# A change to a kernel

A Trainium2 kernel in Tile. Each change is traced through the code before it is run; then its result is given, and at the end why.

## The inputs

From the reference program:

~~~python
kernel_name = 'mk_adj_resnorm_d2_adj_1024_1dfe27'
def setup_inputs(seed: int = 0):
    np.random.seed(seed)
    _w = jnp.asarray
    def _rec_inputs():
        import jax
        import jax.numpy as jnp
        _gk = jax.random.key(seed)
        x = 7.22e-05 + 1 * jax.random.normal(jax.random.fold_in(_gk, 1), (2708, 1024), jnp.float32)
        _a = jax.random.bernoulli(jax.random.fold_in(_gk, 2), 0.00295421, (2708, 2708))
        _a = jnp.logical_or(_a, jnp.swapaxes(_a, -1, -2))
        _a = jnp.logical_or(_a, jnp.eye(2708, dtype=bool))
        adj = _a.astype(jnp.int32)
        return x, adj
    x, adj = _rec_inputs()
    def _L0_gnn_setup():
        import jax, jax.numpy as jnp
        import numpy as np
        N, D, O = (8192, 1024, 1024)
        key = jax.random.key(seed)
        ks = jax.random.split(key, 6)
        s = 1.0 / np.sqrt(D)
        x = jax.random.normal(ks[0], (N, D), dtype=jnp.float32)
        adj = jax.random.randint(ks[1], (N, N), 0, 2, dtype=jnp.int32)
        Wf = jax.random.normal(ks[2], (D, D), dtype=jnp.float32) * s
        Wg = jax.random.normal(ks[3], (D, D), dtype=jnp.float32) * s
        W = jax.random.normal(ks[4], (D, O), dtype=jnp.float32) * s
        bf = jnp.zeros((D,), dtype=jnp.float32)
        bg = jnp.zeros((D,), dtype=jnp.float32)
        bW = jnp.zeros((O,), dtype=jnp.float32)
        return {'x': x, 'adj': adj, 'Wf': Wf, 'bf': bf, 'Wg': Wg, 'bg': bg, 'W': W, 'bW': bW}
    _L0_gnn_all = _L0_gnn_setup()
    _L0_gnn_in = {k: v for k, v in _L0_gnn_all.items() if k in ('Wf', 'bf', 'Wg', 'bg', 'W', 'bW', )}
    del _L0_gnn_all
    def _L1_gnn_setup():
        import jax, jax.numpy as jnp
        import numpy as np
        N = 8192
        F_IN = 1024
        F_OUT = 1024
        ALPHA = 0.2
        NEG_INF = -9000000000000000.0
        key = jax.random.key(seed)
        k0, k1, k2, k3, k4 = jax.random.split(key, 5)
        input = jax.random.normal(k0, (N, F_IN), dtype=jnp.float32)
        W = jax.random.normal(k1, (F_IN, F_OUT), dtype=jnp.float32) * np.sqrt(2.0 / (F_IN + F_OUT)).astype(np.float32)
        a1 = jax.random.normal(k2, (F_OUT, 1), dtype=jnp.float32) * 0.05
        a2 = jax.random.normal(k3, (F_OUT, 1), dtype=jnp.float32) * 0.05
        adj = jax.random.randint(k4, (N, N), 0, 2, dtype=jnp.int32)
        return {'input': input, 'adj': adj, 'W': W, 'a1': a1, 'a2': a2}
    _L1_gnn_all = _L1_gnn_setup()
    _L1_gnn_in = {k: v for k, v in _L1_gnn_all.items() if k in ('W', 'a1', 'a2', )}
    del _L1_gnn_all
    return {
        "x": x,
        "adj": adj,
        "L0_gnn_Wf": _L0_gnn_in["Wf"],
        "L0_gnn_bf": _L0_gnn_in["bf"],
        "L0_gnn_Wg": _L0_gnn_in["Wg"],
        "L0_gnn_bg": _L0_gnn_in["bg"],
        "L0_gnn_W": _L0_gnn_in["W"],
        "L0_gnn_bW": _L0_gnn_in["bW"],
        "L1_gnn_W": _L1_gnn_in["W"],
        "L1_gnn_a1": _L1_gnn_in["a1"],
        "L1_gnn_a2": _L1_gnn_in["a2"],
    }
~~~

## The kernel

This version passes the check below. Parts that the changes do not touch are left out, as marked.

~~~python
from contextlib import ExitStack
import concourse.bass as bass
import concourse.tile as tile
from concourse import mybir
from concourse.masks import make_identity
from concourse._compat import with_exitstack
F32 = mybir.dt.float32
BF16 = mybir.dt.bfloat16
I32 = mybir.dt.int32
AF = mybir.ActivationFunctionType
ALU = mybir.AluOpType
AX = mybir.AxisListType
# ... lines 13 to 21 left out
        last = n - 128 * (nb - 1 - k) - 112 * k
# ... lines 23 to 25 left out
CAP = 40
NONE = 8192
# ... lines 28 to 45 left out
        self.tc, self.engine, self.last = tc, engine, None
# ... lines 47 to 80 left out
def listed_path(ctx, tc, x, adj, Wf, bf, Wg, bg, W, bW, W1, a1, a2, out):
    nc = tc.nc
    P = 128
    N, D = x.shape
    KC = D // P
    H = D // 512
    TW = D + 4
    NB = (N + P - 1) // P
    nsize = [min(P, N - P * b) for b in range(NB)]
    NG = (N + 31) // 32
    nrows = [32] + [P] * (NB - 1)
    valid = [N - 32 * (NG - 1)] + [P] * (NB - 1)
    start = [0] + [valid[0] + P * b for b in range(NB - 1)]
    groups = [[0]] + [list(range(g, g + 4)) for g in range(1, NG, 4)]
    QT = CAP // 4
    Q = 4
    assert len(TILES) == NG == 4 * NB - 3 and max(TILES) <= QT
    R0, R1 = 20, 33
    covers = lambda r: next(g for g in range(1, NG + 1, 4) if sum(TILES[:g]) >= r)
    NSL0 = covers(R1)
    pe, dve, act, pool, sp = (InOrder(tc, e) for e in (nc.tensor, nc.vector, nc.scalar, nc.gpsimd, nc.sync))
    const = ctx.enter_context(tc.tile_pool(name="const", bufs=1))
    small = ctx.enter_context(tc.tile_pool(name="small", bufs=3))
    dram = ctx.enter_context(tc.tile_pool(name="dram", bufs=1, space=bass.MemoryType.DRAM))
    ps_t = ctx.enter_context(tc.tile_pool(name="ps_t", bufs=2, space=bass.MemoryType.PSUM))
    ps_m = ctx.enter_context(tc.tile_pool(name="ps_m", bufs=2, space=bass.MemoryType.PSUM))
    ps_s = ctx.enter_context(tc.tile_pool(name="ps_s", bufs=1, space=bass.MemoryType.PSUM))
    LD = dram.tile([N * Q, QT], I32, name="LD")
# ... lines 109 to 148 stand in the diff
            in_offset=bass.IndirectOffsetOnAxis(ap=idx, axis=0), bounds_check=rows - 1, oob_is_err=False)
    wm = ctx.enter_context(tc.tile_pool(name="wm", bufs=1))
    M = wm.tile([P, KC, D], F32, name="M")
# ... lines 152 to 197 stand in the diff
            at = 0
            for n, a, b in BLOCKS:
                for k, (g0, g1) in ((0, a), (2, b)):
                    if g1 == g0 + 1:
                        nc.gpsimd.iota(h[:, at:at + n, k:k + 2], pattern=[[2, n], [1, 2]], base=g0,
                                       channel_multiplier=0, allow_small_or_imprecise_dtypes=True)
                    else:
# ... lines 205 to 212 stand in the diff
                    nc.gpsimd.tensor_copy(t, rest)
                    nc.gpsimd.dma_start(dst[i:i + 1], t)
                    if i < 2:
# ... lines 216 to 222 stand in the diff
                order += [(Wf, k)] + ([(Wg, k)] if k >= 4 else [])
            order += [(W1, k) for k in range(KC)]
            loaded = []
            def load_weights(upto):
                while len(loaded) < min(upto, len(order)):
                    w, k = order[len(loaded)]
                    t = stage.tile([P, D], F32, name="rows")
                    act.dma_start(t, w[k * P:(k + 1) * P, :])
                    loaded.append(t)
            at = iter(range(len(order)))
            def turned(dst):
                n = next(at)
                load_weights(n + 3)
                t = loaded[n]
                for k0 in range(0, KC, 4):
                    pt = ps_t.tile([P, 4, P], F32, name="pt")
# ... lines 239 to 352 stand in the diff
                    if r + 1 < CAP // 8:
                        nc.vector.match_replace(flat[:n], top, flat[:n], 0.0)
                j2 = cands.tile([P, CAP], F32, name="j2")
                nc.vector.tensor_scalar(j2[:n], L[:n, b, :], 0.0, 0.0, op0=ALU.is_gt, op1=ALU.add,
                                        accum_out=cnt[:n, b:b + 1])
# ... lines 358 to 440 stand in the diff
            pt = ps_t.tile([P, 4, P], F32, name="pt")
            at = slice(64, 64 + n) if halves and k0 and n < P else slice(0, n)
            for k in range(4):
                pe.transpose(pt[:, k, :n], rows[at, (k0 + k) * P:(k0 + k + 1) * P], ident[at, at])
            pts.append(pt)
        yield
        for k0, pt in zip(range(0, KC, 4), pts):
            if halves and k0 and n == P:
                for a, b in ((0, 64), (64, 0)):
                    act.copy(dst[:, k0:k0 + 4, a:a + 64], pt[:, :, b:b + 64])
            else:
                act.copy(dst[:, k0:k0 + 4, :n], pt[:, :, :n])
    def product(n, xT, w, row=None):
        pm = ps_m.tile([P, H, 512], F32, name="pm")
# ... lines 455 to 461 left out
    def half_product(pm, h, n, xT, w, row=None):
# ... lines 463 to 466 left out
    def two_products(n, xT, w, row=None):
        halves = [ps_m.tile([P, H, 512], F32, name="pm") for h in range(H)]
# ... lines 469 to 474 left out
    def split_product(xT, w, parts, row=None, pm=None):
        pm = ps_m.tile([P, H, 512], F32, name="pm") if pm is None else pm
        for h in range(H):
            c = slice(h * 512, (h + 1) * 512)
            if row is not None:
                pe.matmul(pm[:32, h, :], pick[:, row:row + 1].to_broadcast([P, 32]), rows3[:, c], start=True, stop=False)
            for k in range(KC // Q):
                for p in range(Q):
                    i = p * KC // Q + k
                    pe.matmul(pm[32 * p:32 * p + 32, h, :], xT[:, i, :32], w[:, i, c],
                              start=(k == 0 and (row is None or p > 0)), stop=(k + 1 == KC // Q))
        yield
        act.copy(parts, flat(pm))
        yield
        pm = ps_m.tile([P, H, 512], F32, name="pm")
        for h in range(H):
            pe.matmul(pm[:, h, :], rep, parts[:, h * 512:(h + 1) * 512], start=True, stop=True)
        return pm
# ... lines 493 to 498 left out
    flat = lambda pm: pm.rearrange("p h d -> p (h d)")
# ... lines 500 to 516 left out
        for _ in range(3):
# ... lines 518 to 595 left out
                pt = ps_t.tile([P, 4, P], F32, name="pt")
# ... lines 597 to 635 left out
    def masked(u, ks=None):
# ... lines 637 to 641 left out
    class Halves(Layer):
        def soft(self, u, ks):
            k0, n = ks[0], len(ks)
            sc, shape = u.sc[:, k0:k0 + n, :], [P, n, u.T]
# ... lines 646 to 676 left out
        def sums(self, u, po, ks):
# ... lines 678 to 696 left out
        def out(self, u, po, ks, y):
            for rows in self.spans(ks):
                act.activation(y[rows], po[rows], AF.Copy, scale=u.ri[ks[0]][rows])
        def turn(self, y, ks, dst):
            pts = []
            for rows in self.spans(ks):
                pts.append(ps_t.tile([P, 4, P], F32, name="pt"))
                for c in range(4):
                    pe.transpose(pts[-1][:, c, rows], y[rows, c * P:(c + 1) * P], ident[rows, rows])
            yield
            n = 32 * len(ks)
            for h in range(H):
                act.copy(dst[:, 4 * h:4 * h + 4, 32 * ks[0]:32 * ks[0] + n], pts[h % len(pts)][:, :, 64 * h:64 * h + n])
    def load_lists(b):
        for g in groups[b]:
            gather(pool, SL[:, g, :], LD[:, :], idq[:, g:g + 1], N * Q)
    def spread(v, n, name):
        qd = small.tile([P, Q], F32, name=name)
# ... lines 715 to 723 stand in the diff
        seq = [1, 0, *range(2, NB)]
        units = cut(R0, 2, seq)
        lay = Layer(units, [ring], D, x, stp)
        xb, q, qd, F, Fr, xTs, yTs, Wp, y, Z = ({} for _ in range(10))
        def load_x(b):
            xb[b] = xp.tile([P, D], F32, name="xb") if b > 0 else zs[:, :D]
            gather(pool, xb[b][:nrows[b]], x, ids[:nrows[b], b:b + 1])
        def dot(a, v, n, col):
            j = jp.tile([P, D], BF16, name="j")
            dve.scalar_tensor_tensor(j[:n], a, 1.0, v[:n], op0=ALU.mult, op1=ALU.mult, accum_out=col)
        def q_dot(b):
            n = nrows[b]
            qs = small.tile([P, 1], F32, name="qs")
            dot(xb[b][:n], rb, n, qs[:n])
# ... lines 738 to 740 left out
            pt = ps_t.tile([P, 4, P], F32, name="pt")
# ... lines 742 to 745 left out
        def x_turn(b):
            xTs[b] = tp.tile([P, KC, P], F32, name="xT")
            for _ in turn(xb[b], nrows[b], xTs[b]):
                pass
        def f_product(b):
            F[b] = product(nrows[b], xTs.pop(b), M, 0)
        def replicate(b, k):
            Fr[b, k] = frp.tile([P, D], F32, name="Fr")
# ... lines 754 to 767 left out
        def close(b):
            n, m, z = nrows[b], valid[b], Z.pop(b)
            pm = Wp.pop(b)
            def add(h):
# ... lines 772 to 775 left out
            steps = norm(z, n, None if b + 1 < NB else add)
# ... lines 777 to 782 left out
            dot(z[:n, :D], u2b, n, z[:n, D:D + 1])
            dot(z[:n, :D], u1b, n, f1[:n, b:b + 1])
            yield
            if z is not zs:
                pool.memset(z[:, D + 1:], 0.0)
            scatter(T1[:, :], ids[:m, b:b + 1], z[:m])
        def first_gathers(g0, g1):
            at = lay.first[g0]
            dve.tensor_scalar(SL0[:, at:at + g1 - g0], SL[:, g0:g1, :], float(N - 1), None, op0=ALU.min)
            lay.gathers()
        load_x(1)
        load_x(0)
        load_lists(1)
        load_lists(0)
        q_dot(1)
        q_dot(0)
# ... lines 799 to 804 stand in the diff
        lay.most = len(units[0].tiles)
        lay.gathers()
# ... lines 807 to 837 stand in the diff
        f_product(2)
        spread2 = q_spread(2)
# ... lines 840 to 845 stand in the diff
        for g in range(5, max(g for _, g, _ in lay.order[:lay.count]) + 1, 4):
            first_gathers(g, g + 4)
        soft(units[0])
        for _ in spread2:
            pass
        closing, loaded = iter(()), 3
        for k, u in enumerate(units):
            nxt = units[k + 1] if k + 1 < len(units) else None
# ... lines 854 to 857 left out
            po = ps_s.tile([P, H, 512], F32, name="po")
            y[b] = yp.tile([P, D], F32, name="y")
# ... lines 860 to 890 left out
                    Wp[back] = whole(split_product(yTs.pop(back)[0], Wt, frp.tile([P, D], F32, name="Fr"), 1))
# ... lines 892 to 903 left out
            yT = tp.tile([P, KC, P], F32, name="xT")
            steps = turn(y[b], nrows[b], yT, halves=True)
# ... lines 906 to 923 left out
        for _ in yTs[b][1]:
            pass
        Wp[b] = two_products(P, yTs.pop(b)[0], Wt, 1)
        for _ in closing:
            pass
        for _ in close(b):
            pass
    with ExitStack() as s1s:
        new_pool = lambda name, bufs: s1s.enter_context(tc.tile_pool(name=name, bufs=bufs))
        tp, yp = (new_pool(n, 2) for n in ("tp1", "yp1"))
# ... lines 934 to 951 left out
        pt = ps_t.tile([P, 4, P], F32, name="pt")
# ... lines 953 to 997 left out
            pt = ps_t.tile([P, 4, P], F32, name="pt")
# ... lines 999 to 1005 left out
        banks = ps_s.tile([P, H, 512], F32, name="po")
# ... lines 1007 to 1009 left out
                pm.append(ps_m.tile([P, H, 512], F32, name="pm"))
# ... lines 1011 to 1019 left out
        for n, (u, ks) in enumerate(parts):
# ... lines 1021 to 1055 left out
        for _ in turn_half(*turning):
            pass
        for _ in closing:
# ... lines 1059 to 1062 left out
        for _ in closing:
            pass
        for _ in close1(b, prod):
# ... lines 1066 to 1083 left out
):
    nc = tc.nc
    P = 128
    N, D = x.shape
    KC = D // P
    H = D // 512
    size = split_nodes(N)
    NB = len(size)
# ... lines 1092 to 1099 left out
    NG = len(groups)
    gw = [sum(size[i] for i in g) for g in groups]
    goff = [off[g[0]] for g in groups]
    const = ctx.enter_context(tc.tile_pool(name="const", bufs=1))
    small = ctx.enter_context(tc.tile_pool(name="small", bufs=2))
    dram = ctx.enter_context(tc.tile_pool(name="dram", bufs=1, space=bass.MemoryType.DRAM))
    ps_m = ctx.enter_context(tc.tile_pool(name="ps_m", bufs=2, space=bass.MemoryType.PSUM))
    ps_t = ctx.enter_context(tc.tile_pool(name="ps_t", bufs=2, space=bass.MemoryType.PSUM))
    ps_o = ctx.enter_context(tc.tile_pool(name="ps_o", bufs=2, space=bass.MemoryType.PSUM))
# ... lines 1109 to 1112 left out
    G = const.tile([P, KC * N], F32, name="G")
    gT = G.rearrange("p (k n) -> p k n", k=KC)
    ident = const.tile([P, P], F32, name="ident")
# ... lines 1116 to 1120 left out
    f1 = const.tile([P, NB], F32, name="f1")
    f2 = const.tile([P, NB], F32, name="f2")
    turn = [0]
# ... lines 1124 to 1131 left out
            pt = ps_t.tile([P, 4, P], F32, name="pt")
# ... lines 1133 to 1135 left out
    with tc.tile_pool(name="wring", bufs=8) as wring, tc.tile_pool(name="bwp", bufs=1) as bwp:
# ... lines 1137 to 1154 left out
                pm = ps_m.tile([P, 512], F32, name="pm")
# ... lines 1156 to 1189 left out
                pm = ps_m.tile([P, 512], F32, name="pm")
# ... lines 1191 to 1200 left out
            po = ps_o.tile([P, H, 512], F32, name="po")
# ... lines 1202 to 1219 left out
        t = att.tile([P, 512], I32, name="adj")
# ... lines 1221 to 1230 left out
        po = ps_o.tile([P, H, 512], F32, name="po")
        def turn_group(q):
            pt = ps_t.tile([P, 4, P], F32, name="pt")
# ... lines 1234 to 1256 left out
        rows = slice(off[i], off[i] + n)
# ... lines 1258 to 1284 left out
            pm = ps_m.tile([P, 512], F32, name="pm")
# ... lines 1286 to 1314 left out
        po = attend(i, hooks)
# ... lines 1316 to 1325 left out
        po = ps_o.tile([P, H, 512], F32, name="po")
# ... lines 1327 to 1335 left out
        pt = ps_t.tile([P, 4, P], F32, name="pt")
# ... lines 1337 to 1356 left out
        po = attend(i, hooks)
# ... lines 1358 to 1361 left out
def kernel(**inputs):
# ... lines 1363 to 1369 left out
    for name in _INS:
        a = _np.ascontiguousarray(inputs[name])
        arrays[f"in_{name}_dram"] = a
        args.append(nc.dram_tensor(f"in_{name}_dram", a.shape, _mybir.dt.from_np(a.dtype), kind="ExternalInput").ap())
    for i, (shape, dtype) in enumerate(_OUTS):
        dt = _mybir.dt.from_np(_np.dtype(dtype))
        args.append(nc.dram_tensor(f"out_{i}_dram", shape, dt, kind="ExternalOutput").ap())
# ... lines 1377 to 1381 left out
~~~

## The check

Each version is built for the chip and then run in the instruction-level simulator with its race detector on. The run must end, and the outputs must be finite and agree with the reference within bounds. A version can fail by a data race, a semaphore race, a deadlock, NaN or inf, wrong values, a read of memory that it has not written, or a refusal by the build. The simulator fills memory that was never written with NaN and refuses most reads of bytes that still belong to an earlier tile. Tile gives a tile its slot at its first write; tiles of one tag take their slots in the order in which the code first writes them, while other ready work may be reordered; a deadlock over slots is found when the kernel is built.

## Change 1, to the kernel above

~~~diff
--- before.py
+++ after.py
@@ -109,40 +109,40 @@
     T1 = dram.tile([N, TW], F32, name="T1")
     X1S = dram.tile([N, D], F32, name="X1S")
     ident = const.tile([P, P], F32, name="ident")
-    make_identity(nc, ident)
     ones = const.tile([P, 1], F32, name="ones")
-    nc.gpsimd.memset(ones, 1.0)
     pick = const.tile([P, 2], BF16, name="pick")
-    nc.gpsimd.memset(pick, 0.0)
-    nc.gpsimd.memset(pick[0:3, 0:1], 1.0)
-    nc.gpsimd.memset(pick[32:35, 1:2], 1.0)
     stack = const.tile([P, 32], F32, name="stack")
     rep = const.tile([P, Q, 32], F32, name="rep")
     quad = const.tile([P, Q], F32, name="quad")
-    nc.gpsimd.memset(quad, 0.0)
-    for q in range(Q):
-        rows = slice(32 * q, 32 * q + 32)
-        nc.gpsimd.tensor_copy(stack[rows], ident[rows, rows])
-        nc.gpsimd.memset(quad[rows, q:q + 1], 1.0)
-    for q in range(Q):
-        nc.gpsimd.tensor_copy(rep[:, q, :], stack)
-    rep = rep.rearrange("p q i -> p (q i)")
     SL = const.tile([P, NG, QT], I32, name="SL")
     SL0 = const.tile([P, NSL0, QT], I32, name="SL0")
     ids = const.tile([P, NB], I32, name="ids")
-    nc.gpsimd.memset(ids[:, 0:1], 0)
     idq = const.tile([P, NG], I32, name="idq")
     flag = const.tile([1, 1], I32, name="flag")
     bad = const.tile([P, 4], F32, name="bad")
     f1 = const.tile([P, NB], F32, name="f1")
-    nc.gpsimd.memset(f1, 0.0)
     s0 = const.tile([P, 1], F32, name="s0")
+    cols = const.tile([P, 4, KC], F32, name="cols")
+    bgc, bfc, ac = cols[:, 0, :], cols[:, 1, :], cols[:, 2:4, :]
     rows3 = const.tile([P, D], BF16, name="rows3")
-    nc.gpsimd.memset(rows3, 0.0)
     c3, b3 = rows3[0:3], rows3[32:35]
     scores = [const.tile([P, Q, QT], F32, name=f"scores{i}") for i in range(2)]
-    for t in scores:
-        nc.gpsimd.memset(t, 0.0)
+    def constants():
+        nc.gpsimd.memset(ones, 1.0)
+        nc.gpsimd.memset(pick, 0.0)
+        nc.gpsimd.memset(pick[0:3, 0:1], 1.0)
+        nc.gpsimd.memset(pick[32:35, 1:2], 1.0)
+        nc.gpsimd.memset(quad, 0.0)
+        for q in range(Q):
+            rows = slice(32 * q, 32 * q + 32)
+            nc.gpsimd.tensor_copy(stack[rows], ident[rows, rows])
+            nc.gpsimd.memset(quad[rows, q:q + 1], 1.0)
+        for q in range(Q):
+            nc.gpsimd.tensor_copy(rep[:, q, :], stack)
+        nc.gpsimd.memset(ids[:, 0:1], 0)
+        nc.gpsimd.memset(f1, 0.0)
+        for t in scores:
+            nc.gpsimd.memset(t, 0.0)
     def gather(engine, dst, table, idx, rows=N):
         engine.indirect_dma_start(
             out=dst, out_offset=None, in_=table,
@@ -152,46 +152,70 @@
     rb = wm.tile([P, D], F32, name="rb")
     u1b = wm.tile([P, D], F32, name="u1b")
     u2b = wm.tile([P, D], F32, name="u2b")
+    s0s = ExitStack()
+    Wt = s0s.enter_context(tc.tile_pool(name="w0", bufs=1, side="right")).tile([P, KC, D], F32, name="Wt")
+    def u_product(h):
+        half = slice(h * 512, (h + 1) * 512)
+        pm = ps_m.tile([P, H, 512], F32, name="pm")
+        for i in range(KC):
+            for j in range(2):
+                pe.matmul(pm[64 * j:64 * j + 64, 0, :], ac[:, j, i:i + 1].to_broadcast([P, 64]),
+                          Wt[:, i, half], start=(i == 0), stop=(i == KC - 1))
+        def take():
+            for j, u in enumerate((u1b, u2b)):
+                mine, other = 64 * j, 64 - 64 * j
+                act.copy(u[mine:mine + 64, half], pm[mine:mine + 64, 0, :])
+                for q in (0, 32):
+                    act.copy(u[other + q:other + q + 32, half], pm[mine + q:mine + q + 32, 0, :])
+        return take
     NSEG, SEG = 20, 136
     NCL = QT + 1
     with tc.tile_pool(name="pre", bufs=1) as pre:
         iota = pre.tile([P, N], F32, name="iota")
         nc.gpsimd.iota(iota, pattern=[[-1, N]], base=NONE, channel_multiplier=0,
                        allow_small_or_imprecise_dtypes=True)
+        PART = 5 * SEG
+        last = N - P * (NB - 1)
+        assert last <= 32 and Q * PART >= N
+        far = pre.tile([P, 1], F32, name="far")
+        for q in range(Q):
+            nc.gpsimd.memset(far[32 * q:32 * q + 32], -float(PART * q))
+        make_identity(nc, ident)
         L = pre.tile([P, NB, CAP], F32, name="L")
         PL = pre.tile([P, NB, Q, QT], I32, name="PL")
         tot = pre.tile([P, NB], F32, name="tot")
+        tot2 = pre.tile([P, 1], F32, name="tot2")
         cnt = pre.tile([P, NB], F32, name="cnt")
         cls = pre.tile([P, NB], F32, name="cls")
         for t in (tot, cnt, cls):
             nc.vector.memset(t, -1.0)
         nc.vector.memset(L[:, NB - 1, :], 0.0)
+        nc.vector.memset(rows3, 0.0)
         none = pre.tile([P, 1], F32, name="none")
         nc.gpsimd.memset(none, float(NONE))
-        def ramp(name, count, step, base, dtype=F32, part=0):
-            t = pre.tile([P, count], dtype, name=name)
-            nc.gpsimd.iota(t, pattern=[[step, count]], base=base, channel_multiplier=part,
-                           allow_small_or_imprecise_dtypes=True)
-            return t
-        fours = ramp("fours", QT, 4, 0)
-        classes = ramp("classes", NCL, 1, 0)
-        lows = ramp("lows", 32, 1, 0)
+        fours = pre.tile([P, QT], F32, name="fours")
+        classes = pre.tile([P, NCL], F32, name="classes")
+        lows = pre.tile([P, 32], F32, name="lows")
         highs = pre.tile([P, NG], F32, name="highs")
-        rows512 = ramp("rows512", NB, 512, 0)
-        part4 = ramp("part4", 1, 0, 0, part=4)
+        rows512 = pre.tile([P, NB], F32, name="rows512")
+        part4 = pre.tile([P, 1], F32, name="part4")
         lower = pre.tile([P, P], BF16, name="lower")
-        nc.gpsimd.memset(lower, 1.0)
-        nc.gpsimd.affine_select(lower, lower, pattern=[[1, P]], compare_op=ALU.is_gt, fill=0.0,
-                                base=0, channel_multiplier=-1)
         early = pre.tile([P, NB, NB], F32, name="early")
-        nc.gpsimd.memset(early, 1.0)
-        nc.gpsimd.affine_select(early, early, pattern=[[1, NB], [-1, NB]], compare_op=ALU.is_gt, fill=0.0,
-                                base=0, channel_multiplier=0)
         onesb = pre.tile([P, P], BF16, name="onesb")
-        nc.gpsimd.memset(onesb, 1.0)
         qcol = pre.tile([P, 1], F32, name="qcol")
-        for q in range(Q):
-            nc.gpsimd.memset(qcol[32 * q:32 * q + 32], float(q))
+        def ramps():
+            for t, step, part in ((fours, 4, 0), (classes, 1, 0), (lows, 1, 0), (rows512, 512, 0), (part4, 0, 4)):
+                nc.gpsimd.iota(t, pattern=[[step, t.shape[1]]], base=0, channel_multiplier=part,
+                               allow_small_or_imprecise_dtypes=True)
+            nc.gpsimd.memset(lower, 1.0)
+            nc.gpsimd.affine_select(lower, lower, pattern=[[1, P]], compare_op=ALU.is_gt, fill=0.0,
+                                    base=0, channel_multiplier=-1)
+            nc.gpsimd.memset(early, 1.0)
+            nc.gpsimd.affine_select(early, early, pattern=[[1, NB], [-1, NB]], compare_op=ALU.is_gt, fill=0.0,
+                                    base=0, channel_multiplier=0)
+            nc.gpsimd.memset(onesb, 1.0)
+            for q in range(Q):
+                nc.gpsimd.memset(qcol[32 * q:32 * q + 32], float(q))
         def fill_highs():
             nc.gpsimd.memset(highs[:, 0:1], float(GROUPS[0]))
             h = highs[:, 1:].rearrange("p (b k) -> p b k", k=4)
@@ -205,8 +229,69 @@
                         for i, g in enumerate((g0, g1)):
                             nc.gpsimd.memset(h[:, at:at + 1, k + i:k + i + 1], float(g))
                 at += n
-        with tc.tile_pool(name="adjp", bufs=3) as adjp, tc.tile_pool(name="cands", bufs=2) as cands, \
-                tc.tile_pool(name="wt", bufs=1) as wt, tc.tile_pool(name="stage", bufs=3) as stage:
+        bc = lambda t, k, shape: t.unsqueeze(k).to_broadcast(shape)
+        def ranks():
+            eq = pre.tile([P, NB, NCL], F32, name="eq")
+            gt = pre.tile([P, NB, NCL], F32, name="gt")
+            nc.vector.tensor_tensor(eq, bc(cls, 2, [P, NB, NCL]), bc(classes, 1, [P, NB, NCL]), op=ALU.is_equal)
+            nc.vector.tensor_tensor(gt, bc(cls, 2, [P, NB, NCL]), bc(classes, 1, [P, NB, NCL]), op=ALU.is_gt)
+            sumb = pre.tile([P, 2, NCL], BF16, name="sumb")
+            with nc.allow_low_precision("sums of up to 22"):
+                nc.vector.tensor_reduce(sumb[:, 0, :], eq.rearrange("p b e -> p e b"), AX.X, ALU.add)
+                nc.vector.tensor_reduce(sumb[:, 1, :], gt.rearrange("p b e -> p e b"), AX.X, ALU.add)
+            pt = ps_t.tile([P, 4, P], F32, name="pt")
+            pe.matmul(pt[:, 0, :NCL], lower, sumb[:, 0, :], start=True, stop=False)
+            pe.matmul(pt[:, 0, :NCL], onesb, sumb[:, 1, :], start=False, stop=True)
+            yield
+            same = pre.tile([P, NB, NB], F32, name="same")
+            nc.vector.tensor_tensor(same, bc(cls, 2, [P, NB, NB]), bc(cls, 1, [P, NB, NB]), op=ALU.is_equal)
+            nc.vector.tensor_mul(same, same, early)
+            rank = pre.tile([P, 2, NB], F32, name="rank")
+            nc.vector.tensor_reduce(rank[:, 0, :], same, AX.X, ALU.add)
+            nc.vector.tensor_tensor(eq, eq, bc(pt[:, 0, :NCL], 1, [P, NB, NCL]), op=ALU.mult)
+            nc.vector.tensor_reduce(rank[:, 1, :], eq, AX.X, ALU.add)
+            ranki = pre.tile([P, NB], I32, name="ranki")
+            nc.vector.tensor_add(ranki, rank[:, 0, :], rank[:, 1, :])
+            hl = pre.tile([P, 2, NB], I32, name="hl")
+            nc.vector.tensor_scalar(hl[:, 0, :], ranki, 5, None, op0=ALU.logical_shift_right)
+            nc.vector.tensor_scalar(hl[:, 1, :], ranki, 31, None, op0=ALU.bitwise_and)
+            hlf = pre.tile([P, 2, NB], F32, name="hlf")
+            nc.vector.tensor_copy(hlf, hl)
+            low = pre.tile([P, NB, 32], F32, name="low")
+            nc.vector.tensor_tensor(low, bc(hlf[:, 1, :], 2, [P, NB, 32]), bc(lows, 1, [P, NB, 32]), op=ALU.is_equal)
+            low4 = pre.tile([P, NB, 2, 32], BF16, name="low4")
+            act.activation(low4[:, :, 0, :], low, AF.Copy, scale=part4)
+            nc.vector.tensor_tensor(low4[:, :, 1, :], low, bc(rows512, 2, [P, NB, 32]), op=ALU.mult)
+            hot = pre.tile([P, NB, NG], BF16, name="hot")
+            for b0, b1 in ((0, NB // 2), (NB // 2, NB)):
+                shape = [P, b1 - b0, NG]
+                nc.vector.tensor_tensor(hot[:, b0:b1], bc(hlf[:, 0, b0:b1], 2, shape), bc(highs, 1, shape),
+                                        op=ALU.is_equal)
+            pt = ps_t.tile([P, 4, P], F32, name="pt")
+            for b in range(NB):
+                n = nsize[b]
+                pe.matmul(pt[:64, 0, :NG], low4[:n, b].rearrange("p j i -> p (j i)"), hot[:n, b, :],
+                                 start=(b == 0), stop=(b == NB - 1))
+            at64 = pre.tile([64, NG], F32, name="at64")
+            nc.vector.tensor_copy(at64, pt[:64, 0, :NG])
+            pt = ps_t.tile([P, 4, P], F32, name="pt")
+            pe.matmul(pt[:, 0, :NG], rep[:64], at64, start=True, stop=True)
+            nc.vector.tensor_scalar(ids[:32, 0:1], pt[:32, 0, 0:1], 0.25, None, op0=ALU.mult)
+            nc.vector.tensor_scalar(idq, pt[:, 0, :NG], qcol, None, op0=ALU.add)
+            for q in range(Q):
+                rows = slice(32 * q, 32 * q + 32)
+                nc.vector.tensor_scalar(ids[rows, 1:], pt[rows, 0, 1:NG].rearrange("p (b g) -> p g b", g=Q)[:, q, :],
+                                        0.25, None, op0=ALU.mult)
+            t = pre.tile([P, NB], F32, name="badt")
+            nc.vector.scalar_tensor_tensor(t, tot, 1.0, cnt, op0=ALU.mult, op1=ALU.not_equal, accum_out=bad[:, 1:2])
+            t = pre.tile([P, NB], F32, name="badu")
+            nc.vector.tensor_scalar(t, cnt, 0.0, 0.0, op0=ALU.is_equal, op1=ALU.add, accum_out=bad[:, 2:3])
+            t = pre.tile([P, NB], F32, name="badv")
+            nc.vector.tensor_scalar(t, L[:, :, 0], float(NONE), 0.0, op0=ALU.is_gt, op1=ALU.add,
+                                    accum_out=bad[:, 3:4])
+            yield
+        with tc.tile_pool(name="cands", bufs=2) as cands, tc.tile_pool(name="stage", bufs=3) as stage, \
+                tc.tile_pool(name="adjp", bufs=3) as adjp, tc.tile_pool(name="wt", bufs=1) as wt:
             def row_parts(rest, dst):
                 for i in range(3):
                     t = pre.tile([1, 512], BF16, name="part", bufs=2)
@@ -216,7 +301,6 @@
                         nxt = pre.tile([1, 512], F32, name="rest", bufs=3)
                         nc.gpsimd.tensor_tensor(nxt, rest, t, op=ALU.subtract)
                         rest = nxt
-            WfT = wt.tile([P, KC, D], F32, name="WfT")
             half_tile = lambda: wt.tile([P, KC, 512], F32, name="halfT", bufs=2)
             order = [(Wg, k) for k in range(4)]
             for k in range(KC):
@@ -239,114 +323,81 @@
                     for i in range(4):
                         pe.transpose(pt[:, i, :], t[:, (k0 + i) * P:(k0 + i + 1) * P], ident)
                     act.copy(dst[:, k0:k0 + 4, :], pt)
+            late, WgT, cut_row, bias_rows = [], {}, {}, []
+            def m_product(k, h):
+                pm = ps_m.tile([P, H, 512], F32, name="pm")
+                for i in range(KC):
+                    if i == KC // 2:
+                        yield 2
+                    pe.matmul(pm[:, 0, :], Wt[:, i, k * P:(k + 1) * P], WgT[h][:, i, :],
+                              start=(i == 0), stop=(i == KC - 1))
+                late.append(lambda: act.copy(M[:, k, h * 512:(h + 1) * 512], pm[:, 0, :]))
+                yield 2
+            def c_product(h):
+                half = slice(h * 512, (h + 1) * 512)
+                pm = ps_m.tile([P, H, 512], F32, name="pm")
+                for i in range(KC):
+                    if i == KC // 2:
+                        yield 2
+                    pe.matmul(pm[0:64, 0, :], bfc[:, i:i + 1].to_broadcast([P, 64]), WgT[h][:, i, :],
+                              start=(i == 0), stop=(i == KC - 1))
+                    pe.matmul(pm[64:128, 0, :], bgc[:, i:i + 1].to_broadcast([P, 64]),
+                              Wt[:, i, half], start=(i == 0), stop=(i == KC - 1))
+                def take():
+                    crow = pre.tile([1, 512], F32, name="rest", bufs=3)
+                    act.copy(crow, pm[0:1, 0, :])
+                    act.copy(rb[64:128, half], pm[64:128, 0, :])
+                    for q in range(2):
+                        act.copy(rb[32 * q:32 * q + 32, half], pm[64 + 32 * q:96 + 32 * q, 0, :])
+                    row_parts(crow, c3[:, half])
+                late.append(take)
+                yield 2
             def weights():
-                late = []
-                def flush():
-                    while late:
-                        late.pop(0)()
-                def m_product(k, h):
-                    pm = ps_m.tile([P, H, 512], F32, name="pm")
-                    for i in range(KC):
-                        pe.matmul(pm[:, 0, :], WfT[:, i, k * P:(k + 1) * P], WgT[h][:, i, :],
-                                  start=(i == 0), stop=(i == KC - 1))
-                    late.append(lambda: act.copy(M[:, k, h * 512:(h + 1) * 512], pm[:, 0, :]))
-                def c_product(h):
-                    half = slice(h * 512, (h + 1) * 512)
-                    pm = ps_m.tile([P, H, 512], F32, name="pm")
-                    for i in range(KC):
-                        pe.matmul(pm[0:64, 0, :], bfc[:, i:i + 1].to_broadcast([P, 64]), WgT[h][:, i, :],
-                                  start=(i == 0), stop=(i == KC - 1))
-                        pe.matmul(pm[64:128, 0, :], bgc[:, i:i + 1].to_broadcast([P, 64]),
-                                  WfT[:, i, half], start=(i == 0), stop=(i == KC - 1))
-                    def take():
-                        crow = pre.tile([1, 512], F32, name="rest", bufs=3)
-                        act.copy(crow, pm[0:1, 0, :])
-                        act.copy(rb[64:128, half], pm[64:128, 0, :])
-                        for q in range(2):
-                            act.copy(rb[32 * q:32 * q + 32, half], pm[64 + 32 * q:96 + 32 * q, 0, :])
-                        row_parts(crow, c3[:, half])
-                    late.append(take)
-                def u_product(h, wT):
-                    half = slice(h * 512, (h + 1) * 512)
-                    pm = ps_m.tile([P, H, 512], F32, name="pm")
-                    for i in range(KC):
-                        for j in range(2):
-                            pe.matmul(pm[64 * j:64 * j + 64, 0, :], ac[:, j, i:i + 1].to_broadcast([P, 64]),
-                                      wT[:, i, :], start=(i == 0), stop=(i == KC - 1))
-                    def take():
-                        for j, u in enumerate((u1b, u2b)):
-                            mine, other = 64 * j, 64 - 64 * j
-                            act.copy(u[mine:mine + 64, half], pm[mine:mine + 64, 0, :])
-                            for q in (0, 32):
-                                act.copy(u[other + q:other + q + 32, half], pm[mine + q:mine + q + 32, 0, :])
-                    late.append(take)
                 four = pre.tile([32, P], F32, name="four")
                 for i, v in enumerate((bg, bf, a1, a2)):
                     act.dma_start(four[8 * i:8 * i + 8], v.rearrange("(k p) -> k p" if i < 2 else "(k p) o -> k (p o)", p=P))
-                cols = pre.tile([P, 4, KC], F32, name="cols")
-                bgc, bfc, ac = cols[:, 0, :], cols[:, 1, :], cols[:, 2:4, :]
-                WgT = {0: half_tile()}
+                WgT[0] = half_tile()
                 for k in range(4):
                     turned(WgT[0][:, :, k * P:(k + 1) * P])
+                    yield 1
                 pt = ps_t.tile([P, 4, P], F32, name="pt")
                 pe.transpose(pt[:, 0, :32], four, ident[:32, :32])
                 act.copy(cols.rearrange("p v k -> p (v k)"), pt[:, 0, :32])
-                yield
                 WgT[1] = half_tile()
                 for k in range(KC):
-                    flush()
-                    turned(WfT[:, :, k * P:(k + 1) * P])
+                    turned(Wt[:, :, k * P:(k + 1) * P])
+                    yield 1
                     if k >= 4:
                         turned(WgT[1][:, :, (k - 4) * P:(k - 3) * P])
-                    m_product(k, 0)
-                    if k in (2, 5):
-                        half = slice(k // 3 * 512, k // 3 * 512 + 512)
-                        brow = pre.tile([1, 512], F32, name="rest", bufs=3)
-                        act.dma_start(brow, bW[half].rearrange("(o d) -> o d", o=1))
-                        row_parts(brow, b3[:, half])
-                    yield
-                flush()
-                c_product(0)
+                        yield 1
+                    yield from m_product(k, 0)
+                for h in range(H):
+                    yield from c_product(h)
                 t = pre.tile([P, KC], F32, name="bfbg")
                 t1 = pre.tile([P, 1], F32, name="bfbg1")
                 nc.vector.scalar_tensor_tensor(t, bfc, 1.0, bgc, op0=ALU.mult, op1=ALU.mult, accum_out=t1)
                 pt = ps_t.tile([P, 4, P], F32, name="pt")
                 pe.matmul(pt[:, 0, 0:1], ones.to_broadcast([P, P]), t1, start=True, stop=True)
                 act.copy(s0, pt[:, 0, 0:1])
-                yield
-                W1T = None
                 for k in range(KC):
-                    flush()
-                    if k >= 4:
-                        W1T = W1T or half_tile()
-                        turned(W1T[:, :, (k - 4) * P:(k - 3) * P])
-                    m_product(k, 1)
-                    yield
-                flush()
-                c_product(1)
-                yield
-                flush()
-                u_product(0, W1T)
-                W1T = half_tile()
-                for k in range(4):
-                    turned(W1T[:, :, k * P:(k + 1) * P])
-                yield
-                flush()
-                u_product(1, W1T)
-                yield
-                flush()
-            def lists(b):
-                n = nsize[b]
-                t = adjp.tile([P, N], I32, name="adj")
-                sp.dma_start(t[:n], adj[b * P:b * P + n, :])
-                k = t.bitcast(F32)
-                act.activation(k[:n], t[:n], AF.Relu, accum_out=tot[:n, b:b + 1])
-                for cut in ([slice(0, 10 * SEG), slice(10 * SEG, N)] if b == 0 else [slice(0, N)]):
-                    nc.gpsimd.tensor_tensor(k[:n, cut], k[:n, cut], iota[:n, cut], op=ALU.mult)
-                cand = cands.tile([P, NSEG, 8], F32, name="cand")
-                for s in range(NSEG):
-                    nc.vector.max(cand[:n, s, :], k[:n, s * SEG:min((s + 1) * SEG, N)])
-                flat = cand.rearrange("p s e -> p (s e)")
+                    yield from m_product(k, 1)
+                    if k == 3:
+                        for h in range(H):
+                            brow = pre.tile([1, 512], F32, name="brow", bufs=2)
+                            act.dma_start(brow, bW[h * 512:(h + 1) * 512].rearrange("(o d) -> o d", o=1))
+                            bias_rows.append(brow)
+                for k in range(KC):
+                    turned(Wt[:, :, k * P:(k + 1) * P])
+                    yield 1
+            steps, spent = weights(), [0]
+            def work(upto):
+                while spent[0] < upto:
+                    old = list(late)
+                    late.clear()
+                    spent[0] += next(steps, upto)
+                    for take in old:
+                        take()
+            def best(b, n, flat):
                 for r in range(CAP // 8):
                     top = L[:n, b, r * 8:(r + 1) * 8]
                     nc.vector.max(top, flat[:n])
@@ -358,83 +409,79 @@
                 j3 = cands.tile([P, QT], F32, name="j3")
                 nc.vector.tensor_scalar(j3[:n], fours[:n], cnt[:n, b:b + 1], 0.0, op0=ALU.is_lt, op1=ALU.add,
                                         accum_out=cls[:n, b:b + 1])
+            def lists(b):
+                t = adjp.tile([P, N], I32, name="adj")
+                k = t.bitcast(F32)
+                cuts = [slice(0, 10 * SEG), slice(10 * SEG, N)] if b == 0 else [slice(0, N)]
+                for c in cuts:
+                    sp.dma_start(t[:, c], adj[b * P:(b + 1) * P, c])
+                for c, total in zip(cuts, (tot[:, b:b + 1], tot2)):
+                    act.activation(k[:, c], t[:, c], AF.Relu, accum_out=total)
+                for c in cuts:
+                    nc.gpsimd.tensor_tensor(k[:, c], k[:, c], iota[:, c], op=ALU.mult)
+                cand = cands.tile([P, NSEG, 8], F32, name="cand")
+                for s in range(NSEG):
+                    nc.vector.max(cand[:, s, :], k[:, s * SEG:min((s + 1) * SEG, N)])
+                best(b, P, cand.rearrange("p s e -> p (s e)"))
+            def short_lists():
+                t = u2b[:, :PART].bitcast(I32)
+                k, iota4 = u2b[:, :PART], u1b[:, :PART]
+                for q in range(Q):
+                    w = min(PART, N - PART * q)
+                    act.dma_start(t[32 * q:32 * q + last, :w], adj[N - last:N, q * PART:q * PART + w])
+                act.activation(iota4, iota[:, :PART], AF.Identity, bias=far)
+                cand4 = cands.tile([P, 5 * 8 + 1], F32, name="cand4", bufs=1)
+                act.activation(k, t, AF.Relu, accum_out=cand4[:, 40:41])
+                nc.gpsimd.tensor_tensor(k, k, iota4, op=ALU.mult)
+                for s in range(5):
+                    nc.vector.max(cand4[:, s * 8:s * 8 + 8], k[:, s * SEG:(s + 1) * SEG])
+                return cand4
+            def short_best(cand4):
+                cand = cands.tile([32, Q * 40], F32, name="cands", bufs=1)
+                tots = cands.tile([32, Q], F32, name="tots", bufs=1)
+                for q in range(Q):
+                    rows = slice(32 * q, 32 * q + last)
+                    sp.dma_start(cand[:last, 40 * q:40 * q + 40], cand4[rows, :40])
+                    sp.dma_start(tots[:last, q:q + 1], cand4[rows, 40:41])
+                return cand, tots
+            def short_end(cand, tots):
+                nc.vector.tensor_reduce(tot[:last, NB - 1:NB], tots[:last], AX.X, ALU.add)
+                best(NB - 1, last, cand)
             def keep_lists(b):
                 n = nsize[b]
                 act.activation(PL[:n, b], L[:n, b].rearrange("p (t q) -> p q t", q=Q), AF.Relu,
                                      scale=-1.0, bias=none[:n])
                 act.dma_start(LD.rearrange("(n q) t -> n (q t)", q=Q)[b * P:b * P + n, :],
                                     PL[:n, b].rearrange("p q t -> p (q t)"))
-            steps = weights()
-            for b in range(NB):
+            nc.vector.memset(u2b[:, :PART], 0.0)
+            cand4 = short_lists()
+            load_weights(1)
+            for b in range(NB - 1):
                 lists(b)
-                if b > 2:
-                    keep_lists(b - 3)
+                if b == 0:
+                    constants()
+                if b == 1:
+                    ramps()
+                if b == 2:
+                    tail = short_best(cand4)
+                if b == 3:
+                    short_end(*tail)
+                    nc.vector.tensor_add(tot[:, 0:1], tot[:, 0:1], tot2)
                 if b == 4:
                     fill_highs()
-                if b > 0:
-                    next(steps, None)
-            for b in range(NB - 3, NB):
+                if b > 3:
+                    keep_lists(b - 4)
+                work(4 * b + 6)
+            for b in (*range(NB - 5, NB - 2), NB - 1, NB - 2):
                 keep_lists(b)
-            for _ in steps:
-                pass
-        bc = lambda t, k, shape: t.unsqueeze(k).to_broadcast(shape)
-        eq = pre.tile([P, NB, NCL], F32, name="eq")
-        gt = pre.tile([P, NB, NCL], F32, name="gt")
-        nc.vector.tensor_tensor(eq, bc(cls, 2, [P, NB, NCL]), bc(classes, 1, [P, NB, NCL]), op=ALU.is_equal)
-        nc.vector.tensor_tensor(gt, bc(cls, 2, [P, NB, NCL]), bc(classes, 1, [P, NB, NCL]), op=ALU.is_gt)
-        sumb = pre.tile([P, 2, NCL], BF16, name="sumb")
-        with nc.allow_low_precision("sums of up to 22"):
-            nc.vector.tensor_reduce(sumb[:, 0, :], eq.rearrange("p b e -> p e b"), AX.X, ALU.add)
-            nc.vector.tensor_reduce(sumb[:, 1, :], gt.rearrange("p b e -> p e b"), AX.X, ALU.add)
-        pt = ps_t.tile([P, 4, P], F32, name="pt")
-        pe.matmul(pt[:, 0, :NCL], lower, sumb[:, 0, :], start=True, stop=False)
-        pe.matmul(pt[:, 0, :NCL], onesb, sumb[:, 1, :], start=False, stop=True)
-        same = pre.tile([P, NB, NB], F32, name="same")
-        nc.vector.tensor_tensor(same, bc(cls, 2, [P, NB, NB]), bc(cls, 1, [P, NB, NB]), op=ALU.is_equal)
-        nc.vector.tensor_mul(same, same, early)
-        rank = pre.tile([P, 2, NB], F32, name="rank")
-        nc.vector.tensor_reduce(rank[:, 0, :], same, AX.X, ALU.add)
-        nc.vector.tensor_tensor(eq, eq, bc(pt[:, 0, :NCL], 1, [P, NB, NCL]), op=ALU.mult)
-        nc.vector.tensor_reduce(rank[:, 1, :], eq, AX.X, ALU.add)
-        ranki = pre.tile([P, NB], I32, name="ranki")
-        nc.vector.tensor_add(ranki, rank[:, 0, :], rank[:, 1, :])
-        hl = pre.tile([P, 2, NB], I32, name="hl")
-        nc.vector.tensor_scalar(hl[:, 0, :], ranki, 5, None, op0=ALU.logical_shift_right)
-        nc.vector.tensor_scalar(hl[:, 1, :], ranki, 31, None, op0=ALU.bitwise_and)
-        hlf = pre.tile([P, 2, NB], F32, name="hlf")
-        nc.vector.tensor_copy(hlf, hl)
-        low = pre.tile([P, NB, 32], F32, name="low")
-        nc.vector.tensor_tensor(low, bc(hlf[:, 1, :], 2, [P, NB, 32]), bc(lows, 1, [P, NB, 32]), op=ALU.is_equal)
-        low4 = pre.tile([P, NB, 2, 32], BF16, name="low4")
-        act.activation(low4[:, :, 0, :], low, AF.Copy, scale=part4)
-        nc.vector.tensor_tensor(low4[:, :, 1, :], low, bc(rows512, 2, [P, NB, 32]), op=ALU.mult)
-        hot = pre.tile([P, NB, NG], BF16, name="hot")
-        for b0, b1 in ((0, NB // 2), (NB // 2, NB)):
-            shape = [P, b1 - b0, NG]
-            nc.vector.tensor_tensor(hot[:, b0:b1], bc(hlf[:, 0, b0:b1], 2, shape), bc(highs, 1, shape),
-                                    op=ALU.is_equal)
-        pt = ps_t.tile([P, 4, P], F32, name="pt")
-        for b in range(NB):
-            n = nsize[b]
-            pe.matmul(pt[:64, 0, :NG], low4[:n, b].rearrange("p j i -> p (j i)"), hot[:n, b, :],
-                             start=(b == 0), stop=(b == NB - 1))
-        at64 = pre.tile([64, NG], F32, name="at64")
-        nc.vector.tensor_copy(at64, pt[:64, 0, :NG])
-        pt = ps_t.tile([P, 4, P], F32, name="pt")
-        pe.matmul(pt[:, 0, :NG], rep[:64], at64, start=True, stop=True)
-        nc.vector.tensor_scalar(ids[:32, 0:1], pt[:32, 0, 0:1], 0.25, None, op0=ALU.mult)
-        nc.vector.tensor_scalar(idq, pt[:, 0, :NG], qcol, None, op0=ALU.add)
-        for q in range(Q):
-            rows = slice(32 * q, 32 * q + 32)
-            nc.vector.tensor_scalar(ids[rows, 1:], pt[rows, 0, 1:NG].rearrange("p (b g) -> p g b", g=Q)[:, q, :],
-                                    0.25, None, op0=ALU.mult)
-        t = pre.tile([P, NB], F32, name="badt")
-        nc.vector.scalar_tensor_tensor(t, tot, 1.0, cnt, op0=ALU.mult, op1=ALU.not_equal, accum_out=bad[:, 1:2])
-        t = pre.tile([P, NB], F32, name="badu")
-        nc.vector.tensor_scalar(t, cnt, 0.0, 0.0, op0=ALU.is_equal, op1=ALU.add, accum_out=bad[:, 2:3])
-        t = pre.tile([P, NB], F32, name="badv")
-        nc.vector.tensor_scalar(t, L[:, :, 0], float(NONE), 0.0, op0=ALU.is_gt, op1=ALU.add,
-                                accum_out=bad[:, 3:4])
+            work(89)
+            ranking = ranks()
+            next(ranking)
+            work(94)
+            next(ranking)
+            work(97)
+            for h, brow in enumerate(bias_rows):
+                row_parts(brow, b3[:, h * 512:(h + 1) * 512])
     def turn(rows, n, dst, halves=False):
         pts = []
         for k0 in range(0, KC, 4):
@@ -715,9 +762,8 @@
         dve.tensor_scalar(qd[:n], quad[:n], v, None, op0=ALU.mult)
         return qd
     ring = ctx.enter_context(tc.tile_pool(name="ring", bufs=1)).tile([P, R0, TW], F32, name="ring")
-    with ExitStack() as s0s:
+    with s0s:
         new_pool = lambda name, bufs: s0s.enter_context(tc.tile_pool(name=name, bufs=bufs))
-        Wt = new_pool("w0", 1).tile([P, KC, D], F32, name="Wt")
         tp, frp = new_pool("tp", 2), new_pool("frp", Q)
         stp, xp, yp, jp = (new_pool(n, 1) for n in ("stp0", "xp", "yp", "jp0"))
         zs = new_pool("zp", 1).tile([P, TW], F32, name="z")
@@ -799,6 +845,7 @@
         lay.most = len(units[0].tiles) // 2
         first_gathers(1, 5)
         x_turn(1)
+        takes = [u_product(0)]
         spread0, spread1 = q_spread(0), q_spread(1)
         next(spread1)
         load_x(2)
@@ -807,31 +854,40 @@
         load_lists(2)
         lay.most += len(units[1].tiles)
         first_gathers(0, 1)
-        x_turn(0)
         halves = two_products(P, xTs.pop(1), M, 0)
+        takes.pop()()
         pool.memset(zs[:, D:], 0.0)
         load_lists(3)
         next(spread0)
         for steps in (spread1, spread0):
             for _ in steps:
                 pass
+        xTs[0] = tp.tile([P, KC, P], F32, name="xT")
+        turn0 = turn(xb[0], nrows[0], xTs[0])
+        next(turn0)
+        for k in range(Q):
+            Fr[1, k] = frp.tile([P, D], F32, name="Fr")
+        def take_half(copy, ks, h):
+            c = slice(h * 512, (h + 1) * 512)
+            for k in ks:
+                for p in range(Q):
+                    copy(Fr[1, k][32 * p:32 * p + 32, c], halves[h][32 * k:32 * k + 32, h, :])
+        take_half(act.copy, (0, 1), 0)
+        take_half(dve.tensor_copy, (2, 3), 0)
+        take_half(act.copy, (0, 1), 1)
+        for _ in turn0:
+            pass
+        small_f = split_product(xTs.pop(0), M, yp.tile([P, D], F32, name="y"), 0,
+                                ps_s.tile([P, H, 512], F32, name="po"))
+        next(small_f)
         xTs[2] = tp.tile([P, KC, P], F32, name="xT")
         turn2 = turn(xb[2], nrows[2], xTs[2])
         next(turn2)
-        small_f = split_product(xTs.pop(0), M, yp.tile([P, D], F32, name="y"), 0,
-                                ps_s.tile([P, H, 512], F32, name="po"))
+        take_half(act.copy, (2, 3), 1)
+        for _ in turn2:
+            pass
         next(small_f)
-        for k in range(Q):
-            Fr[1, k] = frp.tile([P, D], F32, name="Fr")
-        for ks in ((0, 1), (2, 3)):
-            for h in range(H):
-                c = slice(h * 512, (h + 1) * 512)
-                for k in ks:
-                    for p in range(Q):
-                        act.copy(Fr[1, k][32 * p:32 * p + 32, c], halves[h][32 * k:32 * k + 32, h, :])
-            for _ in turn2:
-                pass
-        next(small_f)
+        takes = [u_product(1)]
         q_dot(2)
         load_x(3)
         load_lists(4)
@@ -840,6 +896,7 @@
         next(spread2)
         Fr[0, 0] = zs[:, :D]
         act.copy(Fr[0, 0], flat(whole(small_f)))
+        takes.pop()()
         act.dma_start(Wt, W.rearrange("(k p) d -> p k d", p=P))
         dots(units[0], 0, len(units[0].tiles))
         lay.most = len(lay.order)
~~~

### Trace

1. Hunks in order.
 - Constants move into `constants()`. `cols` becomes a const tile, and `rep = rep.rearrange(...)` goes.
 - `Wt` moves to an early right-side pool and replaces `WfT`. `u_product(h)` now reads `Wt` and takes a `ps_m` tile "pm".
 - `far`, `tot2` and `ramps()` appear, and `rows3` is cleared on VectorE.
 - `ranks()` becomes a generator inside the inner pools, using `ps_t` "pt".
 - `weights()` yields costs, and `work(upto)` drives it with deferred copies.
 - The last 20 rows go through `short_lists`, `short_best` and `short_end`, using `u1b` and `u2b` as scratch.
 - In layer 0, `u_product(0)` and `u_product(1)` are added with later `takes.pop()()` calls. `take_half` splits the `Fr[1, k]` copies, and `turn0` and `small_f` are reordered.

2. Constants. `ident` is written by `make_identity` before `turned` uses it. `cols` is filled by `act.copy(cols.rearrange(...))` ahead of c_product. `constants()` runs after `lists(0)`, before `ones` is read by the s0 product and before `rep` is read in `ranks`. Each moved name keeps a writer before its first read.

3. `rep` is now `[P, Q, 32]` where it is the stationary operand. Is `rep[:64]` legal? It is 4 × 32 contiguous columns. The Trainium skill's SBUF page describes an operand as a start address plus step and count pairs, with partitions taken from dim 0 alone, so the chip can express it. Whether the builder insists on two dims is not printed; this stays a residual risk.

4. Short block. N = 2708 gives NB = 22 and last = 20. PART = 680, and quarter 3 is 2708 − 2040 = 668 wide. `memset(u2b[:, :PART], 0.0)` covers columns 668 to 679 and rows 20 to 31 of each quarter. `far` is 0, −680, −1360, −2040, so iota4 in quarter q is 8192 − (680q + j), the right code. Five max segments of 136 give 40 candidates, and four quarters fill the 160 columns of `cand`. Column 40 carries the totals, which are reduced into `tot[:last, 21]`. Values and bounds agree.

5. `lists(0)` accumulates into `tot[:, 0:1]` and `tot2`; at b = 3 they are added, before `ranks` compares `tot` with `cnt`. For b = 1 to 20, zip stops after one cut. This closes.

6. `work`. Costs are 4 (Wg), 12 (turns), 32, 8, 32 and 8, total 96. The final `work(97)` exhausts the generator. A product's copy runs after the following step. In m_product(1, 1), for example, the first half is issued, then m_product(0, 1)'s copy is released, so two pm slots suffice. The `order` list has 24 entries, and `turned` is called 4 + 12 + 8 = 24 times in the same sequence. W1 turns overwrite `Wt` only after the last m_product is traced, and Tile orders those accesses.

7. `ranks` holds one pt across `work(94)`, which allocates further pts. Its reader is `nc.vector.tensor_tensor(eq, eq, bc(pt...))`, which needs no later PE or ACT instruction. A slot wait there resolves.

8. First `u_product(0)` in layer 0. Its pm takes slot A. `halves = two_products(...)` wants two pms: B at once, A after the take. The take is the next pm-related ACT work, and its inputs are the u matmuls, traced before two_products. It can run while PE waits for A, so no cycle arises.

9. `take_half` reads both halves. The ACT calls cover ks 0 and 1 for h = 0, then ks 0 and 1 for h = 1, and finally 2 and 3 for h = 1. DVE covers 2 and 3 for h = 0. All four (ks, h) combinations are copied once before `takes = [u_product(1)]`. The first `small_f` stage uses `po` in `ps_s`, not a pm. Both pm slots can therefore be free when u_product(1) begins.

10. Second `u_product(1)`, traced by pm slot. Traced sequence: `takes = [u_product(1)]` (pm 1), `f_product(2)` (pm 2, stored in `F[2]`), `next(spread2)`, `act.copy(Fr[0, 0], flat(whole(small_f)))`, `takes.pop()()`. `small_f` has had two `next` calls: matmuls, then `act.copy(parts, flat(pm))`. The remainder run by `whole` opens `pm = ps_m.tile([P, H, 512], F32, name="pm")`, pm 3. The pool has `bufs=2`, and each tile is two banks; with ps_t (2) and ps_s (2) all eight banks are used.

11. Can pm 3 find a slot? Pm 1 is freed only after the copies inside take, issued through `act` after `act.copy(Fr[0, 0], ...)`. `act` is an `InOrder` wrapper, so those copies follow that copy. But that copy reads pm 3, whose matmuls wait for a slot. Through pm 1 the loop is pm 3 → take → `act.copy(Fr[0, 0])` → pm 3.

12. Can pm 2 break it? `F[2]` is a product result that feeds `replicate`, whose calls come in the later unit loop. Its body is left out. If it copies on ACT, it also stands behind the blocked copy; the printed copies into `Fr` are mostly on ACT. A read on DVE would come after unit 0's dots and could only help if no earlier DVE work needs `Fr[0, 0]`. Before this change only pm 2 and pm 3 were live here, which fitted two slots; now three tiles overlap.

13. Weighing. The list, rank and weight rewrites close, and `rep`'s shape is an unproved builder question. The slot cycle at pm 3 follows from printed allocation order and ACT order, with `replicate`'s engine and the body of `InOrder` unseen. The forecast is a slot deadlock found at build.

Verdict before the run: it deadlocks (chance of passing: 17 in 100).

### Result

The version was refused by the build.

~~~text
ValueError: Not enough space for pool "wt" with 32 kb per partition, max_allocated=0 in MemoryType.SB. There was 27.375 kb per partition left
  Pool allocated at kernel.py:294
  line 1435, in kernel: tile_two_graph_attention_layers(tc, *args)
  line 77, in tile_two_graph_attention_layers: unfit = listed_path(tc, x, adj, Wf, bf, Wg, bg, W, bW, W1, a1, a2, out)
~~~

## Trying a fix

Pool "wt" needs 32 kb: two `halfT` buffers of 8 * 512 * 4 bytes. The message leaves 27.375 kb, 4.625 kb short. `Wt` merely replaces `WfT`; the growth includes two `brow` tiles, 2 kb each even on one partition, and the `cand4`, `cands` and `tots` scratch. The `brow` line sets it off, but 4 kb alone is not enough. A repair must free 4.625 kb. Returning `brow` to `rest` frees 4 kb: both `crow` chains precede it. `same`, 22 * 22 * 4 = 1936 bytes, is last read before `low` is written, so they can share one buffer. Steps 10 and 11 name another cycle: pm 3 waits for a take queued behind its own reader. The take moves before `act.copy(Fr[0, 0], ...)`; that it would deadlock is likely, resting on left-out `InOrder` and `replicate`.

~~~diff
--- before.py
+++ after.py
@@ -244,5 +244,5 @@
             pe.matmul(pt[:, 0, :NCL], onesb, sumb[:, 1, :], start=False, stop=True)
             yield
-            same = pre.tile([P, NB, NB], F32, name="same")
+            same = pre.tile([P, NB, 32], F32, name="low")[:, :, :NB]
             nc.vector.tensor_tensor(same, bc(cls, 2, [P, NB, NB]), bc(cls, 1, [P, NB, NB]), op=ALU.is_equal)
             nc.vector.tensor_mul(same, same, early)
@@ -384,5 +384,5 @@
                     if k == 3:
                         for h in range(H):
-                            brow = pre.tile([1, 512], F32, name="brow", bufs=2)
+                            brow = pre.tile([1, 512], F32, name="rest", bufs=3)
                             act.dma_start(brow, bW[h * 512:(h + 1) * 512].rearrange("(o d) -> o d", o=1))
                             bias_rows.append(brow)
@@ -895,7 +895,7 @@
         spread2 = q_spread(2)
         next(spread2)
+        takes.pop()()
         Fr[0, 0] = zs[:, :D]
         act.copy(Fr[0, 0], flat(whole(small_f)))
-        takes.pop()()
         act.dma_start(Wt, W.rearrange("(k p) d -> p k d", p=P))
         dots(units[0], 0, len(units[0].tiles))
~~~

About 5.9 kb returns to the left side, giving roughly 33.2 kb for the 32 kb pool. Two `brow` tiles leave one `rest` buffer for the first difference; the second takes the first row's freed buffer, so that chain closes. The earlier take frees pm 1 for pm 3. Risks are the 128 bytes that `cols` adds to `const` through both layers, the unseen pools there, and any other slot or ordering fault that the refusal hid. Passing is more likely than not. Chance of passing: 69 in 100.

The patched version read memory that it had not written, or went out of bounds.

~~~text
RuntimeError: Attempt to read data for sbuf tensor fours_131 (id: 38) accessed memory that's uninitialized
~~~

### A second try, on top of the first

The first fault is gone and another that it hid now shows: the pool fits and the build ends, so the simulator reaches a read of `fours`. The refused build had kept that read out of sight. The loop calls `lists(0)`, whose `best` compares `fours[:n]` with `cnt` to make `cls`. The only writer of `fours` is now the first entry of `ramps()`, called after `lists(1)` at b == 1. Before change 1, `ramp("fours", QT, 4, 0)` wrote it ahead of every list. Reads by block 0, and by block 1 too, therefore precede the write in program order, and Tile cannot order them behind a later write. Step 2 followed some of the other constants and missed this one. The repair must write `fours` before `lists(0)`. The remaining `ramps()` targets are first read in `ranks()`, so they may stay deferred.

~~~diff
--- before.py
+++ after.py
@@ -195,4 +195,6 @@
         nc.gpsimd.memset(none, float(NONE))
         fours = pre.tile([P, QT], F32, name="fours")
+        nc.gpsimd.iota(fours, pattern=[[4, QT]], base=0, channel_multiplier=0,
+                       allow_small_or_imprecise_dtypes=True)
         classes = pre.tile([P, NCL], F32, name="classes")
         lows = pre.tile([P, 32], F32, name="lows")
@@ -205,5 +207,5 @@
         qcol = pre.tile([P, 1], F32, name="qcol")
         def ramps():
-            for t, step, part in ((fours, 4, 0), (classes, 1, 0), (lows, 1, 0), (rows512, 512, 0), (part4, 0, 4)):
+            for t, step, part in ((classes, 1, 0), (lows, 1, 0), (rows512, 512, 0), (part4, 0, 4)):
                 nc.gpsimd.iota(t, pattern=[[step, t.shape[1]]], base=0, channel_multiplier=part,
                                allow_small_or_imprecise_dtypes=True)
~~~

`fours` gets all its 10 columns on 128 partitions before the first `best`, with the same step and base as before the change. No tile or byte is added, so the space total holds. `iota`, `far`, `none` and `ident` are also written before their first readers, and `highs`, `lower`, `early`, `onesb` and `qcol` before `ranks()`. What could still fail is a later read or a wrong value in the reordered layer 0, which no run has reached. Passing is likely. Chance of passing: 82 in 100.

The patched version passed the check.

The run confirms that the pools now fit and that `fours` is written before its first read; the patched version was not run on a chip. The patch cures both demonstrated faults and keeps the deferred constants and the other ramps. It gives up `brow`'s own buffers and the separate buffer of `same`. Moving `takes.pop()()` was a guess resting on left-out lines, marked likely; no run tested it alone, so that hunk is not proven.

## Why change 1 failed

All pools open together must fit in one partition. That rule comes from the message; the SBUF page of the Trainium skill gives about 208 KiB usable. Before the change `brow` took a `rest` buffer, and the last block had no scratch tiles of its own.

The second rule is that a tile needs a writer ahead of its first reader in program order. The simulator fills unwritten memory with NaN and here refused the read. A later write cannot serve an earlier reader.

On a chip. The build refuses this version, so no program exists and nothing reaches a chip.

The trace in hindsight. No step adds up the SBUF space; step 10 counts PSUM banks only. Step 1 does not list `brow`, and step 4 checks the values in the short block but not the new tiles `cand4`, `cands` and `tots`.

The printed tiles suffice, unpadded, in bytes: const at least 7812 (with `NSL0` at its minimum 5, since one group holds at most 10), wm 45056, w0 32768, pre 48588, cands 2500, stage 12288, adjp 32496, wt 32768. That is 214276 against about 208 KiB, over by more than 1,200 before `small` and any padding.

Step 2 ends with "Each moved name keeps a writer before its first read", which is false for `fours`: `best` reads it in `lists(0)` and `lists(1)`, ahead of `ramps()`. So step 13's "The list, rank and weight rewrites close" is false as well: the list code reads `fours` unwritten.

Steps 10 to 13 name a slot cycle at `act.copy(Fr[0, 0], flat(whole(small_f)))`. The first build stopped earlier and the first try already moved the take, so no run shows that cycle; from the printed lines it is likely. In the patched version `takes.pop()()` stands before that copy, so the release of the first "pm" tile no longer waits behind it.

To carry over. When a change moves a large buffer to an outer pool and adds small tiles beside it, add up all pools open at the innermost allocation in bytes, counting a one-row tile at its full width per partition times `bufs`. When it defers the writes of constants into a function, follow each constant to its first reader, through helpers such as `best`, and compare that with the place of the call.
